# A change to a kernel

A Trainium2 kernel in Tile for eight cores. Each change is traced through the code before it is run; then its result is given, and at the end why.

## The inputs

From the reference program:

~~~python
kernel_name = 'mk_prb_d1_jaxref_r4_488456'
_drawn_inputs = setup_float32
def setup_float32(seed: int=0):
    np.random.seed(seed)
    _w = jnp.asarray
    def _L0_attn_setup():
        import jax, jax.numpy as jnp
        import numpy as np
        B, L, D = (4, 1024, 256)
        LN_EPS = 1e-05
        SCAN_EPS = 1e-08
        key = jax.random.key(0)
        ks = jax.random.split(key, 5)
        s = 1.0 / np.sqrt(D)
        return {'X': jax.random.normal(ks[0], (B, L, D), dtype=jnp.float32), 'Wa': jax.random.normal(ks[1], (D, D), dtype=jnp.float32) * s, 'ba': jnp.zeros((D,), dtype=jnp.float32), 'Wb': jax.random.normal(ks[2], (D, D), dtype=jnp.float32) * s, 'bb': jnp.zeros((D,), dtype=jnp.float32), 'Wc': jax.random.normal(ks[3], (D, D), dtype=jnp.float32) * s, 'bc': jnp.zeros((D,), dtype=jnp.float32), 'gamma': jnp.ones((D,), dtype=jnp.float32), 'beta': jnp.zeros((D,), dtype=jnp.float32), 'h0': jax.random.normal(ks[4], (1, D), dtype=jnp.float32)}
    _L0_attn_in = _L0_attn_setup()
    def _L0_ffn_setup():
        import jax, jax.numpy as jnp
        import numpy as np
        EMB = 256
        FF = 4 * EMB
        def _ternary(w):
            scale = jnp.maximum(jnp.mean(jnp.abs(w)), 1e-08)
            w_t = jnp.clip(jnp.round(w / scale), -1.0, 1.0)
            return w + jax.lax.stop_gradient(w_t - w)
        key = jax.random.key(0)
        kx, k1, k2, kb1, kb2 = jax.random.split(key, 5)
        x = jax.random.normal(kx, (4, 512, EMB), dtype=jnp.float32)
        lim1 = 1.0 / np.sqrt(EMB)
        lim2 = 1.0 / np.sqrt(FF)
        W1 = jax.random.uniform(k1, (FF, EMB), jnp.float32, -lim1, lim1)
        b1 = jax.random.uniform(kb1, (FF,), jnp.float32, -lim1, lim1)
        W2 = jax.random.uniform(k2, (EMB, FF), jnp.float32, -lim2, lim2)
        b2 = jax.random.uniform(kb2, (EMB,), jnp.float32, -lim2, lim2)
        return {'x': x, 'W1': W1, 'b1': b1, 'W2': W2, 'b2': b2}
    _L0_ffn_in = _L0_ffn_setup()
    _d = {'L0_attn_X': _L0_attn_in['X'], 'L0_attn_Wa': _L0_attn_in['Wa'], 'L0_attn_ba': _L0_attn_in['ba'], 'L0_attn_Wb': _L0_attn_in['Wb'], 'L0_attn_bb': _L0_attn_in['bb'], 'L0_attn_Wc': _L0_attn_in['Wc'], 'L0_attn_bc': _L0_attn_in['bc'], 'L0_attn_gamma': _L0_attn_in['gamma'], 'L0_attn_beta': _L0_attn_in['beta'], 'L0_attn_h0': _L0_attn_in['h0'], 'L0_ffn_W1': _L0_ffn_in['W1'], 'L0_ffn_b1': _L0_ffn_in['b1'], 'L0_ffn_W2': _L0_ffn_in['W2'], 'L0_ffn_b2': _L0_ffn_in['b2']}
    _x0 = _d['L0_attn_X']
    _d['L0_attn_X'] = jax.random.normal(jax.random.fold_in(jax.random.key(0), 1), (4, 1024, 256), dtype=_x0.dtype)
    del _x0
    return _d
def setup_float32(seed=0):
    import zlib
    import numpy as np
    out = dict(_drawn_inputs(seed))
    spreads = {'L0_attn_ba': (0.0, 0.8),
     'L0_attn_bb': (0.0, 2.0),
     'L0_attn_bc': (0.0, 2.0),
     'L0_attn_gamma': (1.0, 0.6),
     'L0_attn_beta': (0.0, 0.8)}
    factors = {'L0_attn_Wa': 8.0,
     'L0_attn_Wb': 8.0,
     'L0_attn_Wc': 8.0,
     'L0_attn_h0': 39.373,
     'L0_ffn_b1': 24.272,
     'L0_ffn_b2': 64.0}
    for name, (base, spread) in spreads.items():
        noise = np.random.default_rng([zlib.crc32(name.encode()), seed]).standard_normal(out[name].shape)
        drawn = base * np.exp(spread * noise) if base else spread * noise
        out[name] = jnp.asarray(drawn.astype(out[name].dtype))
    for name, factor in factors.items():
        out[name] = (out[name] * factor).astype(out[name].dtype)
    return out
def setup_inputs():
    return {k: jnp.asarray(v).astype(jnp.bfloat16) for k, v in setup_float32(0).items()}
~~~

## The kernel

This version passes the check below.

~~~python
import math
import concourse.tile as tile
from concourse import masks, mybir
from concourse.replica_groups import get_cc_xor_peer_info
EPS = 1e-5
SCAN_EPS = 1e-8
HALF_NEG_LN_SCAN_EPS = -0.5 * math.log(SCAN_EPS)
ALL = ("core_a", "core_b", "hbm")
def input_shard_spec():
    return {
        "L0_attn_X": (("core_a", "core_b"), "hbm", None),
        "L0_attn_Wb": (ALL, None),
        "L0_attn_Wc": (ALL, None),
        "L0_ffn_W1": (ALL, None),
        "L0_ffn_W2": (None, ALL),
    }
def kernel(tc, ins, outs):
    nc = tc.nc
    dt = mybir.dt
    bf, f32, u16, i16 = dt.bfloat16, dt.float32, dt.uint16, dt.int16
    A = mybir.AluOpType
    AF = mybir.ActivationFunctionType
    AX = mybir.AxisListType
    ET = mybir.EngineType
    x_in = ins["L0_attn_X"]
    out = outs[0]
    with (
        tc.sbuf_pool(name="sb", bufs=1) as sb,
        tc.psum_pool(name="ps", bufs=1) as ps,
    ):
        every = sb.tile([128, 2, 4, 4, 256], bf, name="every")
        parts = sb.tile([128, 8, 2], f32, name="parts")
        wbc = sb.tile([128, 2, 2, 8, 32], bf, name="wbc")
        wall = [sb.tile([128, 8, 256], bf, name=f"wall{i}") for i in range(2)]
        cin = [sb.tile([128, 1], f32, name=f"cin{e}") for e in range(2)]
        hin = [sb.tile([128, 1], f32, name=f"hin{e}") for e in range(2)]
        remote = [t[:] for t in (every, parts, wbc, *wall, *cin, *hin)]
        with (
            tc.manual_schedule(engines={ET.PE, ET.DVE, ET.Activation, ET.Pool, ET.SP}),
            tc.collective(replica_groups=[list(range(8))], shared_outs=remote, sems=14) as cc,
        ):
            s_part, s_bc = cc.sems[0], cc.sems[1]
            s_w, s_c, s_h, s_out = cc.sems[2:4], cc.sems[4:6], cc.sems[6:8], cc.sems[8:12]
            s_sent, s_mine = cc.sems[12], cc.sems[13]
            n_sent = nc.gpsimd.remote_dma_broadcast_local_sem_inc
            def to(arm, xor):
                pi = get_cc_xor_peer_info(arm.logical, xor)
                return dict(pid=pi.peer_pid, routing_id=pi.peer_routing_id, dma_engine_mask=pi.peer_dma_mask)
            def engines_to(arm, xor):
                return bin(get_cc_xor_peer_info(arm.logical, xor).peer_dma_mask).count("1")
            def engines_from(arm, xor):
                return bin(get_cc_xor_peer_info(arm.logical ^ xor, xor).peer_dma_mask).count("1")
            x = sb.tile([128, 4, 256], bf, name="x")
            xr = x_in[0].rearrange("(j p) d -> p j d", p=128)
            nc.sync.dma_start(out=x[:, 0:2, :], in_=xr[:, 0:2, :])
            nc.scalar.dma_start(out=x[:, 2:4, :], in_=xr[:, 2:4, :])
            wraw = sb.tile([128, 512], bf, name="wraw")
            nc.sync.dma_start(out=wraw[:, 0:256], in_=ins["L0_ffn_W1"][:, :])
            nc.scalar.dma_start(out=wraw[:, 256:512].rearrange("p (t f) -> p t f", t=2), in_=ins["L0_ffn_W2"].rearrange("(t p) f -> p t f", p=128))
            wna = sb.tile([128, 2, 256], bf, name="wna")
            nc.sync.dma_start(out=wna[:], in_=ins["L0_attn_Wa"].rearrange("(t p) d -> p t d", p=128))
            bcraw = sb.tile([64, 256], bf, name="bcraw")
            vA = sb.tile([6, 128], bf, name="vA")
            vB = sb.tile([12, 128], bf, name="vB")
            rows = sb.tile([1, 256], bf, name="rows")
            b2 = sb.tile([128, 256], bf, name="b2")
            def vec(eng, dst, name, row, n):
                src = ins[name]
                src = src[0] if len(src.shape) == 2 else src
                eng.dma_start(out=dst[row : row + n, :], in_=src.rearrange("(r c) -> r c", c=128))
            vec(nc.sync, vA, "L0_attn_gamma", 0, 2)
            vec(nc.sync, vA, "L0_attn_beta", 2, 2)
            vec(nc.sync, vA, "L0_attn_ba", 4, 2)
            nc.sync.dma_start(out=bcraw[0:32, :], in_=ins["L0_attn_Wb"][:, :])
            nc.sync.dma_start(out=bcraw[32:64, :], in_=ins["L0_attn_Wc"][:, :])
            nc.gpsimd.dma_start(out=b2[:], in_=ins["L0_ffn_b2"].rearrange("(o d) -> o d", o=1).broadcast_to([128, 256]))
            onesb = sb.tile([128, 128], bf, name="onesb")
            nc.vector.memset(onesb[:], 1.0)
            ident = sb.tile([128, 128], bf, name="ident")
            masks.make_identity(nc, ident[:])
            mhalf = sb.tile([128, 1], f32, name="mhalf")
            nc.vector.memset(mhalf[:], -0.5)
            ones = sb.tile([128, 128], f32, name="ones")
            nc.vector.memset(ones[:], 1.0)
            zeros = sb.tile([128, 512], f32, name="zeros")
            nc.vector.memset(zeros[:], 0.0)
            junk = sb.tile([128, 1], f32, name="junk")
            nc.scalar.activation(junk[:], mhalf[:], AF.Softplus)
            half = sb.tile([128, 128], bf, name="half")
            nc.gpsimd.tensor_scalar(out=half[:], in0=ident[:], scalar1=0.5, scalar2=None, op0=A.mult)
            cc.wait_entry_barrier(synchronizes=remote)
            nc.sync.dma_start(out=rows[:], in_=ins["L0_attn_bb"].rearrange("(o d) -> o d", o=1))
            vec(nc.sync, vB, "L0_attn_h0", 0, 2)
            vec(nc.sync, vB, "L0_attn_bc", 2, 2)
            vec(nc.sync, vB, "L0_ffn_b1", 4, 8)
            def bank(i, shape, dtype, name):
                return ps.tile(shape, dtype, tag=f"b{i}", bufs=1, name=name)
            warm = bank(5, [128, 512], f32, "warm")
            def keep_warm(n):
                for _ in range(n):
                    nc.tensor.matmul(warm[:], lhsT=onesb[:], rhs=onesb[:, None, :].broadcast_to([128, 4, 128]), start=True, stop=True)
            keep_warm(7)
            st = sb.tile([128, 4, 6], f32, name="st")
            mv = sb.tile([128, 4, 2], f32, name="mv")
            vz = sb.tile([128, 4], f32, name="vz")
            vx = sb.tile([128, 4], f32, name="vx")
            rz = sb.tile([128, 4], f32, name="rz")
            rx = sb.tile([128, 4], f32, name="rx")
            mz = sb.tile([128, 1], f32, name="mz")
            z = [sb.tile([128, 256], bf, name=f"z{j}") for j in range(4)]
            xn = [sb.tile([128, 256], bf, name=f"xn{j}") for j in range(4)]
            r = [sb.tile([128, 2, 256], f32, name=f"r{c}") for c in range(2)]
            xb = [sb.tile([128, 2, 256], f32, name=f"xb{c}") for c in range(2)]
            def add_b2(c):
                for jj in range(2):
                    nc.gpsimd.tensor_tensor(out=xb[c][:, jj, :], in0=x[:, 2 * c + jj, :], in1=b2[:], op=A.add)
            def bn_stats(j):
                nc.vector.bn_stats(out=st[:, j, :], in_=x[:, j, :])
            def bn_aggr(j):
                nc.vector.bn_aggr(out=mv[:, j, :], in_=st[:, j : j + 1, :])
            def rstd_z(g):
                sl = slice(2 * g, 2 * g + 2)
                nc.vector.tensor_scalar(out=vz[:, sl], in0=mv[:, sl, 1], scalar1=1.0 + EPS, scalar2=EPS * EPS, op0=A.mult, op1=A.add)
                nc.gpsimd.tensor_tensor(out=rz[:, sl], in0=vz[:, sl], in1=mhalf[:].broadcast_to([128, 2]), op=A.pow)
            def norm(eng, dst, j, rs):
                eng.tensor_scalar(out=dst[:], in0=x[:, j, :], scalar1=mv[:, j, 0:1], scalar2=rs[:, j : j + 1], op0=A.subtract, op1=A.mult)
            part = sb.tile([128, 2], f32, name="part")
            aw = sb.tile([128, 512], bf, name="aw")
            add_b2(0)
            bn_stats(0)
            bn_stats(1)
            bn_aggr(0)
            bn_aggr(1)
            bn_stats(2)
            rstd_z(0)
            bn_stats(3)
            bn_aggr(2)
            nc.vector.tensor_scalar(out=aw[:].bitcast(u16), in0=wraw[:].bitcast(u16), scalar1=0x7FFF, scalar2=None, op0=A.bitwise_and)
            bn_aggr(3)
            tw = bank(4, [128, 512], bf, "tw")
            for k in range(4):
                nc.tensor.transpose(tw[:, k * 128 : (k + 1) * 128], wraw[:, k * 128 : (k + 1) * 128], ident[:])
            twa = bank(6, [128, 2, 256], bf, "twa")
            for k in range(2):
                for e in range(2):
                    nc.tensor.transpose(twa[:, k, e * 128 : (e + 1) * 128], wna[:, e, k * 128 : (k + 1) * 128], ident[:])
            sums = bank(3, [128, 4], f32, "sums")
            for i in range(2):
                for k in range(2):
                    nc.tensor.matmul(sums[:, i : i + 1], lhsT=aw[:, (2 * i + k) * 128 : (2 * i + k + 1) * 128], rhs=onesb[:, 0:1], start=k == 0, stop=k == 1)
            waT = sb.tile([128, 2, 256], bf, name="waT")
            nc.scalar.copy(part[:], sums[:, 0:2])
            nc.scalar.copy(waT[:], twa[:])
            tbc = bank(7, [128, 2, 64], bf, "tbc")
            for k in range(2):
                nc.tensor.transpose(tbc[:, k, :], bcraw[:, k * 128 : (k + 1) * 128], ident[0:64, 0:64])
            mbc = sb.tile([128, 2, 2, 32], bf, name="mbc")
            nc.scalar.copy(mbc[:].rearrange("p k w f -> p k (w f)"), tbc[:])
            tvA = bank(0, [128, 6], bf, "tvA")
            nc.tensor.transpose(tvA[:], vA[:], ident[0:6, 0:6])
            vAT = sb.tile([128, 6], f32, name="vAT")
            keep_warm(2)
            rstd_z(1)
            nc.vector.tensor_scalar(out=vx[:], in0=mv[:, :, 1], scalar1=EPS, scalar2=None, op0=A.add)
            cc.remote_dma_broadcast_einops(parts[:], part[:], remote_sem=s_part, repeat="R p f -> S p R f", local_sem=s_sent)
            norm(nc.vector, z[0], 0, rz)
            norm(nc.vector, z[1], 1, rz)
            nc.gpsimd.tensor_tensor(out=rx[:], in0=vx[:], in1=mhalf[:].broadcast_to([128, 4]), op=A.pow)
            cc.remote_dma_broadcast_einops(wbc[:], mbc[:], remote_sem=s_bc, repeat="R p k w f -> S p k w R f", local_sem=s_sent)
            nc.vector.scalar_tensor_tensor(out=mz[:], in0=mv[:, 3, 0:1], scalar=-1.0, in1=rz[:, 3:4], op0=A.mult, op1=A.mult)
            norm(nc.vector, z[2], 2, rz)
            nc.scalar.activation(z[3][:], x[:, 3, :], AF.Identity, bias=mz[:], scale=rz[:, 3:4])
            nc.vector.tensor_copy(vAT[:], tvA[:])
            gam, bet, ba = vAT[:, 0:2], vAT[:, 2:4], vAT[:, 4:6]
            bah = sb.tile([128, 2, 2], f32, name="bah")
            nc.vector.tensor_scalar(out=bah[:, 0, :], in0=ba, scalar1=-1.0, scalar2=None, op0=A.mult)
            nc.vector.tensor_scalar(out=bah[:, 1, :], in0=ba, scalar1=0.5, scalar2=None, op0=A.mult)
            zT = [sb.tile([128, 512], bf, name=f"zT{k}") for k in range(2)]
            tz = [bank(6 + k, [128, 512], bf, f"tz{k}") for k in range(2)]
            tvB = bank(1, [128, 12], bf, "tvB")
            vBT = sb.tile([128, 12], f32, name="vBT")
            h0, bc, b1 = vBT[:, 0:2], vBT[:, 2:4], vBT[:, 4:12]
            for j in range(4):
                for k in range(2):
                    nc.tensor.transpose(tz[k][:, j * 128 : (j + 1) * 128], z[j][:, k * 128 : (k + 1) * 128], ident[:])
                if j == 1:
                    nc.tensor.transpose(tvB[:], vB[:], ident[0:12, 0:12])
            nc.vector.tensor_copy(vBT[:], tvB[:])
            cc.wait_inc(s_part, 16, acquire=[parts[:]])
            tot = sb.tile([128, 2], f32, name="tot")
            nc.vector.tensor_reduce(out=tot[:], in_=parts[:].rearrange("p r w -> p w r"), op=A.add, axis=AX.X)
            keep_warm(1)
            nc.tensor.matmul(sums[:, 2:4], lhsT=ones[:], rhs=tot[:], start=True, stop=True)
            keep_warm(2)
            nc.vector.tensor_scalar(out=zT[0][:], in0=tz[0][:], scalar1=gam[:, 0:1], scalar2=bet[:, 0:1], op0=A.mult, op1=A.add)
            nc.scalar.activation(zT[1][:], tz[1][:], AF.Identity, bias=bet[:, 1:2], scale=gam[:, 1:2])
            pa = [bank(e, [128, 512], f32, f"pa{e}") for e in range(2)]
            for k in range(2):
                for e in range(2):
                    nc.tensor.matmul(pa[e][:], lhsT=waT[:, k, e * 128 : (e + 1) * 128], rhs=zT[k][:], start=k == 0, stop=k == 1)
            keep_warm(2)
            sc = sb.tile([128, 2], f32, name="sc")
            nc.vector.tensor_scalar(out=sc[:], in0=sums[:, 2:4], scalar1=1.0 / 262144.0, scalar2=1e-8, op0=A.mult, op1=A.max)
            norm(nc.gpsimd, xn[0], 0, rx)
            norm(nc.gpsimd, xn[1], 1, rx)
            inv = sb.tile([128, 2], f32, name="inv")
            norm(nc.vector, xn[2], 2, rx)
            nc.vector.reciprocal(inv[:], sc[:])
            q = [sb.tile([128, 256], i16, name=f"q{i}") for i in range(2)]
            wt = [sb.tile([128, 256], bf, name=f"wt{i}") for i in range(2)]
            def send_w(i):
                cc.remote_dma_broadcast_einops(wall[i][:], wt[i][:], remote_sem=s_w[i], repeat="R p f -> S p R f", local_sem=s_sent)
            def scale_w(i):
                nc.vector.tensor_scalar(out=q[i][:], in0=tw[:, 256 * i : 256 * i + 256], scalar1=inv[:, i : i + 1], scalar2=1.0, op0=A.mult, op1=A.min)
            def clip_w(i):
                nc.vector.tensor_scalar(out=wt[i][:], in0=q[i][:], scalar1=-1.0, scalar2=None, op0=A.max)
            scale_w(0)
            scale_w(1)
            clip_w(0)
            norm(nc.vector, xn[3], 3, rx)
            clip_w(1)
            send_w(0)
            cs, sp = [], []
            spsum = sb.tile([128, 2], f32, name="spsum")
            msg = sb.tile([128, 2], f32, name="msg")
            for e in range(2):
                t = sb.tile([128, 512], f32, name=f"sp{e}")
                nc.scalar.activation(t[:], pa[e][:], AF.Softplus, bias=bah[:, 0, e : e + 1], scale=-1.0, accum_out=spsum[:, e : e + 1])
                sp.append(t)
                nc.gpsimd.tensor_scalar(out=msg[:, e : e + 1], in0=spsum[:, e : e + 1], scalar1=-0.5, scalar2=HALF_NEG_LN_SCAN_EPS, op0=A.mult, op1=A.add)
                for arm in tc.SwitchCoreId([ET.Pool], n=128):
                    if arm.logical % 2 == 0:
                        cc.remote_dma(cin[e][:], msg[:, e : e + 1], remote_sem=s_c[e], local_sem=s_mine, **to(arm, 1))
                        cc.wait_inc(s_mine, engines_to(arm, 1), acquire_for_writing=[msg[:, e : e + 1]])
                        nc.gpsimd.memset(cin[e][:], HALF_NEG_LN_SCAN_EPS)
                        nc.gpsimd.tensor_scalar(out=hin[e][:], in0=h0[:, e : e + 1], scalar1=2.0, scalar2=None, op0=A.mult)
                    else:
                        cc.wait_inc(s_c[e], engines_from(arm, 1), acquire=[cin[e][:]])
            nc.scalar.activation(junk[:], mhalf[:], AF.Gelu)
            send_w(1)
            cc.wait_inc(s_bc, 16, acquire=[wbc[:]])
            onesr = onesb[0:1, None, :].broadcast_to([1, 4, 128])
            def project(w, name, banks, bias, e):
                t = bank(banks[e], [128, 512], f32, f"{name}{e}")
                for k in range(2):
                    nc.tensor.matmul(t[:], lhsT=wbc[:, k, w, 4 * e : 4 * e + 4, :].rearrange("p r f -> p (r f)"), rhs=zT[k][:], start=k == 0, stop=k == 1 and not bias)
                if bias:
                    nc.tensor.matmul(t[:], lhsT=rows[:, e * 128 : (e + 1) * 128], rhs=onesr, start=False, stop=True)
                return t
            tx = bank(6, [128, 2, 512], bf, "tx")
            for j in (2, 3, 0, 1):
                for k in range(2):
                    nc.tensor.transpose(tx[:, k, j * 128 : (j + 1) * 128], xn[j][:, k * 128 : (k + 1) * 128], ident[:])
            pb = [project(0, "pb", (2, 3), True, e) for e in range(2)]
            pc = [project(1, "pc", (4, 1), False, 0)]
            xT = sb.tile([128, 2, 512], bf, name="xT")
            for e in range(2):
                c = sb.tile([128, 512], f32, name=f"cs{e}")
                nc.vector.tensor_tensor_scan(c[:], sp[e][:], zeros[:], 0.0, A.add, A.add)
                cs.append(c)
                if e == 0:
                    nc.vector.tensor_copy(xT[:], tx[:])
            for i in range(2):
                cc.wait_inc(s_w[i], 16, acquire=[wall[i][:]])
            hT = [sb.tile([128, 8, 256], bf, name=f"hT{c}") for c in range(2)]
            acc = [None, None]
            ph = {}
            def ffn1(p):
                c, g = divmod(p, 4)
                ph[p] = bank((7, 0, 5, 7, 0, 5, 2, 3)[p], [128, 2, 256], f32, f"ph{p}")
                for i in range(2):
                    for k in range(2):
                        nc.tensor.matmul(ph[p][:, i, :], lhsT=wall[0][:, 2 * g + i, k * 128 : (k + 1) * 128], rhs=xT[:, k, c * 256 : (c + 1) * 256], start=k == 0, stop=k == 1)
            def gelu(p):
                c, g = divmod(p, 4)
                for i in range(2):
                    f = 2 * g + i
                    nc.scalar.activation(hT[c][:, f, :], ph[p][:, i, :], AF.Gelu, bias=b1[:, f : f + 1])
            def ffn2(p):
                c, g = divmod(p, 4)
                if g == 0:
                    acc[c] = bank(6 + c, [128, 2, 256], f32, f"acc{c}")
                for i in range(2):
                    for jj in range(2):
                        nc.tensor.matmul(acc[c][:, jj, :], lhsT=hT[c][:, 2 * g + i, jj * 128 : (jj + 1) * 128], rhs=wall[1][:, 2 * g + i, :], start=g + i + jj == 0, stop=False, skip_group_check=True)
            def add_y(c):
                for e in range(2):
                    for jj in range(2):
                        j = 2 * c + jj
                        nc.tensor.matmul(acc[c][:, jj, e * 128 : (e + 1) * 128], lhsT=y_sb[e][:, j * 128 : (j + 1) * 128], rhs=half[:], start=False, stop=e == 1, skip_group_check=True)
            a_sb, w_sb, u_sb, h_sb = {}, {}, {}, {}
            def tanh_a(e):
                t = sb.tile([128, 512], f32, name=f"ta{e}")
                nc.scalar.activation(t[:], pa[e][:], AF.Tanh, bias=bah[:, 1, e : e + 1], scale=0.5)
                a_sb[e] = sb.tile([128, 512], f32, name=f"a{e}")
                nc.gpsimd.tensor_scalar(out=a_sb[e][:], in0=t[:], scalar1=0.5, scalar2=0.5, op0=A.mult, op1=A.add)
            def tanh_w(e):
                w_sb[e] = sb.tile([128, 512], f32, name=f"tw{e}")
                nc.scalar.activation(w_sb[e][:], cs[e][:], AF.Tanh, bias=cin[e][:], scale=-0.5)
            def residual(c):
                for jj in range(2):
                    j = 2 * c + jj
                    nc.gpsimd.tensor_tensor(out=r[c][:, jj, :], in0=xb[c][:, jj, :], in1=xn[j][:], op=A.add)
            def scan_h(e):
                u_sb[e] = sb.tile([128, 512], f32, name=f"u{e}")
                nc.vector.scalar_tensor_tensor(out=u_sb[e][:], in0=w_sb[e][:], scalar=1.0, in1=pb[e][:], op0=A.add, op1=A.mult)
                h_sb[e] = sb.tile([128, 512], f32, name=f"h{e}")
                for arm in tc.SwitchCoreId([ET.Pool], n=128):
                    if arm.logical % 2:
                        cc.wait_inc(s_h[e], engines_from(arm, 1), acquire=[hin[e][:]])
                nc.vector.tensor_tensor_scan(h_sb[e][:], a_sb[e][:], u_sb[e][:], hin[e][:], A.mult, A.add)
                for arm in tc.SwitchCoreId([ET.Pool], n=128):
                    if arm.logical % 2 == 0:
                        cc.remote_dma(hin[e][:], h_sb[e][:, 511:512], remote_sem=s_h[e], local_sem=s_mine, **to(arm, 1))
                        if e == 0:
                            cc.wait_inc(s_mine, engines_to(arm, 1), acquire_for_writing=[h_sb[e][:]])
            tanh_a(0)
            tanh_w(0)
            ffn1(0)
            ffn1(1)
            scan_h(0)
            gelu(0)
            tanh_a(1)
            tanh_w(1)
            ffn1(2)
            ffn2(0)
            gelu(1)
            pc.append(project(1, "pc", (4, 1), False, 1))
            ffn1(3)
            ffn2(1)
            add_b2(1)
            residual(0)
            gelu(2)
            ffn1(4)
            ffn2(2)
            gelu(3)
            ffn1(5)
            ffn2(3)
            pcs = sb.tile([128, 512], f32, name="pcs")
            nc.scalar.activation(pcs[:], pc[0][:], AF.Identity, bias=bc[:, 0:1])
            y_sb = [sb.tile([128, 512], bf, name=f"y{e}") for e in range(2)]
            residual(1)
            scan_h(1)
            for c in range(2):
                sl = slice(256 * c, 256 * c + 256)
                nc.gpsimd.tensor_tensor(out=y_sb[0][:, sl], in0=pcs[:, sl], in1=h_sb[0][:, sl], op=A.mult)
                nc.vector.scalar_tensor_tensor(out=y_sb[1][:, sl], in0=pc[1][:, sl], scalar=bc[:, 1:2], in1=h_sb[1][:, sl], op0=A.add, op1=A.mult)
            fo = [sb.tile([128, 2, 256], bf, name=f"fo{c}") for c in range(2)]
            gelu(4)
            ffn2(4)
            gelu(5)
            ffn1(6)
            ffn2(5)
            gelu(6)
            ffn1(7)
            add_y(0)
            nc.vector.tensor_tensor(out=fo[0][:], in0=acc[0][:], in1=r[0][:], op=A.add)
            ffn2(6)
            gelu(7)
            ffn2(7)
            add_y(1)
            nc.vector.tensor_tensor(out=fo[1][:], in0=acc[1][:], in1=r[1][:], op=A.add)
            cc.wait_inc(s_sent, 4 * n_sent, acquire_for_writing=[part[:], mbc[:], wt[0][:], wt[1][:]], block_collective=True)
            ov = out.rearrange("b (h j p) d -> h p b j d", h=2, p=128)
            for arm in tc.SwitchCoreId([ET.Pool, ET.SP], n=128):
                rank = arm.logical % 8
                if rank != 0:
                    if rank % 2 == 0:
                        cc.wait_inc(s_mine, engines_to(arm, 1), acquire_for_writing=[h_sb[1][:]])
                    for c in range(2):
                        sl = slice(2 * c, 2 * c + 2)
                        cc.remote_dma(every[:, rank % 2, rank // 2, sl, :], fo[c][:], remote_sem=s_out[2 * (rank % 2) + c], local_sem=s_mine, **to(arm, rank))
                        cc.wait_inc(s_mine, engines_to(arm, rank), acquire_for_writing=[fo[c][:]], block_collective=c == 1)
                else:
                    cc.wait_inc(s_mine, engines_to(arm, 1), acquire_for_writing=[h_sb[1][:]], block_collective=True)
                    for c in range(2):
                        sl = slice(2 * c, 2 * c + 2)
                        nc.sync.dma_start(out=ov[0][:, 0, sl, :], in_=fo[c][:])
                        for h in range(2):
                            n = sum(engines_from(arm, 2 * b + h) for b in range(4) if 2 * b + h)
                            cc.wait_inc(s_out[2 * h + c], n, acquire=[every[:, h, :, sl, :]])
                            for b in range(4):
                                if 2 * b + h:
                                    nc.sync.dma_start(out=ov[h][:, b, sl, :], in_=every[:, h, b, sl, :])
~~~

## The check

Each version is built for the chip and then run in the instruction-level simulator with its race detector on. The run must end, and the outputs must be finite and agree with the reference within bounds. A version can fail by a data race, a semaphore race, a deadlock, NaN or inf, wrong values, a read of memory that it has not written, or a refusal by the build. The simulator fills memory that was never written with NaN and refuses most reads of bytes that still belong to an earlier tile. Tile gives a tile its slot at its first write; tiles of one tag take their slots in the order in which the code first writes them, while other ready work may be reordered; a deadlock over slots is found when the kernel is built.

## Change 1, to the kernel above

~~~diff
--- before.py
+++ after.py
@@ -37,11 +37,11 @@
         remote = [t[:] for t in (every, parts, wbc, *wall, *cin, *hin)]
         with (
             tc.manual_schedule(engines={ET.PE, ET.DVE, ET.Activation, ET.Pool, ET.SP}),
-            tc.collective(replica_groups=[list(range(8))], shared_outs=remote, sems=14) as cc,
+            tc.collective(replica_groups=[list(range(8))], shared_outs=remote, sems=15) as cc,
         ):
             s_part, s_bc = cc.sems[0], cc.sems[1]
             s_w, s_c, s_h, s_out = cc.sems[2:4], cc.sems[4:6], cc.sems[6:8], cc.sems[8:12]
-            s_sent, s_mine = cc.sems[12], cc.sems[13]
+            s_sent, s_mine, s_fin = cc.sems[12:15]
             n_sent = nc.gpsimd.remote_dma_broadcast_local_sem_inc
             def to(arm, xor):
                 pi = get_cc_xor_peer_info(arm.logical, xor)
@@ -126,7 +126,6 @@
                 eng.tensor_scalar(out=dst[:], in0=x[:, j, :], scalar1=mv[:, j, 0:1], scalar2=rs[:, j : j + 1], op0=A.subtract, op1=A.mult)
             part = sb.tile([128, 2], f32, name="part")
             aw = sb.tile([128, 512], bf, name="aw")
-            add_b2(0)
             bn_stats(0)
             bn_stats(1)
             bn_aggr(0)
@@ -185,6 +184,7 @@
                     nc.tensor.transpose(tz[k][:, j * 128 : (j + 1) * 128], z[j][:, k * 128 : (k + 1) * 128], ident[:])
                 if j == 1:
                     nc.tensor.transpose(tvB[:], vB[:], ident[0:12, 0:12])
+                    keep_warm(1)
             nc.vector.tensor_copy(vBT[:], tvB[:])
             cc.wait_inc(s_part, 16, acquire=[parts[:]])
             tot = sb.tile([128, 2], f32, name="tot")
@@ -236,6 +236,7 @@
                         nc.gpsimd.tensor_scalar(out=hin[e][:], in0=h0[:, e : e + 1], scalar1=2.0, scalar2=None, op0=A.mult)
                     else:
                         cc.wait_inc(s_c[e], engines_from(arm, 1), acquire=[cin[e][:]])
+                        cc.wait_inc(s_h[e], engines_from(arm, 1), acquire=[hin[e][:]])
             nc.scalar.activation(junk[:], mhalf[:], AF.Gelu)
             send_w(1)
             cc.wait_inc(s_bc, 16, acquire=[wbc[:]])
@@ -305,31 +306,33 @@
                 u_sb[e] = sb.tile([128, 512], f32, name=f"u{e}")
                 nc.vector.scalar_tensor_tensor(out=u_sb[e][:], in0=w_sb[e][:], scalar=1.0, in1=pb[e][:], op0=A.add, op1=A.mult)
                 h_sb[e] = sb.tile([128, 512], f32, name=f"h{e}")
-                for arm in tc.SwitchCoreId([ET.Pool], n=128):
-                    if arm.logical % 2:
-                        cc.wait_inc(s_h[e], engines_from(arm, 1), acquire=[hin[e][:]])
                 nc.vector.tensor_tensor_scan(h_sb[e][:], a_sb[e][:], u_sb[e][:], hin[e][:], A.mult, A.add)
+            def send_h(e):
                 for arm in tc.SwitchCoreId([ET.Pool], n=128):
                     if arm.logical % 2 == 0:
                         cc.remote_dma(hin[e][:], h_sb[e][:, 511:512], remote_sem=s_h[e], local_sem=s_mine, **to(arm, 1))
                         if e == 0:
                             cc.wait_inc(s_mine, engines_to(arm, 1), acquire_for_writing=[h_sb[e][:]])
+            add_b2(0)
             tanh_a(0)
             tanh_w(0)
+            residual(0)
             ffn1(0)
             ffn1(1)
             scan_h(0)
+            send_h(0)
             gelu(0)
             tanh_a(1)
             tanh_w(1)
+            add_b2(1)
+            scan_h(1)
+            send_h(1)
             ffn1(2)
             ffn2(0)
             gelu(1)
             pc.append(project(1, "pc", (4, 1), False, 1))
             ffn1(3)
             ffn2(1)
-            add_b2(1)
-            residual(0)
             gelu(2)
             ffn1(4)
             ffn2(2)
@@ -339,46 +342,59 @@
             pcs = sb.tile([128, 512], f32, name="pcs")
             nc.scalar.activation(pcs[:], pc[0][:], AF.Identity, bias=bc[:, 0:1])
             y_sb = [sb.tile([128, 512], bf, name=f"y{e}") for e in range(2)]
-            residual(1)
-            scan_h(1)
             for c in range(2):
                 sl = slice(256 * c, 256 * c + 256)
                 nc.gpsimd.tensor_tensor(out=y_sb[0][:, sl], in0=pcs[:, sl], in1=h_sb[0][:, sl], op=A.mult)
                 nc.vector.scalar_tensor_tensor(out=y_sb[1][:, sl], in0=pc[1][:, sl], scalar=bc[:, 1:2], in1=h_sb[1][:, sl], op0=A.add, op1=A.mult)
+            residual(1)
             fo = [sb.tile([128, 2, 256], bf, name=f"fo{c}") for c in range(2)]
+            ov = out.rearrange("b (h j p) d -> h p b j d", h=2, p=128)
+            def finish(c):
+                add_y(c)
+                nc.vector.tensor_tensor(out=fo[c][:], in0=acc[c][:], in1=r[c][:], op=A.add)
+            def send(arm, c):
+                rank = arm.logical % 8
+                cc.remote_dma(every[:, rank % 2, rank // 2, 2 * c : 2 * c + 2, :], fo[c][:], remote_sem=s_out[2 * (rank % 2) + c], local_sem=s_fin, **to(arm, rank))
+            def sent(arm, c):
+                cc.wait_inc(s_fin, engines_to(arm, arm.logical % 8), acquire_for_writing=[fo[c][:]], block_collective=c == 1)
+            def store(arm, h, c):
+                sl = slice(2 * c, 2 * c + 2)
+                if h == 0:
+                    nc.sync.dma_start(out=ov[0][:, 0, sl, :], in_=fo[c][:])
+                n = sum(engines_from(arm, 2 * b + h) for b in range(4) if 2 * b + h)
+                cc.wait_inc(s_out[2 * h + c], n, acquire=[every[:, h, :, sl, :]])
+                for b in range(4):
+                    if 2 * b + h:
+                        nc.sync.dma_start(out=ov[h][:, b, sl, :], in_=every[:, h, b, sl, :])
+            def finish_first(half_):
+                for arm in tc.SwitchCoreId([ET.PE, ET.DVE, ET.Pool, ET.SP], n=128):
+                    if arm.logical % 2 == half_:
+                        finish(0)
+                        if arm.logical % 8:
+                            send(arm, 0)
+                            sent(arm, 0)
+                    if arm.logical % 8 == 0:
+                        store(arm, half_, 0)
             gelu(4)
             ffn2(4)
             gelu(5)
             ffn1(6)
+            finish_first(0)
             ffn2(5)
             gelu(6)
             ffn1(7)
-            add_y(0)
-            nc.vector.tensor_tensor(out=fo[0][:], in0=acc[0][:], in1=r[0][:], op=A.add)
             ffn2(6)
+            finish_first(1)
             gelu(7)
             ffn2(7)
-            add_y(1)
-            nc.vector.tensor_tensor(out=fo[1][:], in0=acc[1][:], in1=r[1][:], op=A.add)
+            finish(1)
             cc.wait_inc(s_sent, 4 * n_sent, acquire_for_writing=[part[:], mbc[:], wt[0][:], wt[1][:]], block_collective=True)
-            ov = out.rearrange("b (h j p) d -> h p b j d", h=2, p=128)
             for arm in tc.SwitchCoreId([ET.Pool, ET.SP], n=128):
-                rank = arm.logical % 8
-                if rank != 0:
-                    if rank % 2 == 0:
-                        cc.wait_inc(s_mine, engines_to(arm, 1), acquire_for_writing=[h_sb[1][:]])
-                    for c in range(2):
-                        sl = slice(2 * c, 2 * c + 2)
-                        cc.remote_dma(every[:, rank % 2, rank // 2, sl, :], fo[c][:], remote_sem=s_out[2 * (rank % 2) + c], local_sem=s_mine, **to(arm, rank))
-                        cc.wait_inc(s_mine, engines_to(arm, rank), acquire_for_writing=[fo[c][:]], block_collective=c == 1)
+                if arm.logical % 2 == 0:
+                    cc.wait_inc(s_mine, engines_to(arm, 1), acquire_for_writing=[h_sb[1][:]], block_collective=True)
+                if arm.logical % 8:
+                    send(arm, 1)
+                    sent(arm, 1)
                 else:
-                    cc.wait_inc(s_mine, engines_to(arm, 1), acquire_for_writing=[h_sb[1][:]], block_collective=True)
-                    for c in range(2):
-                        sl = slice(2 * c, 2 * c + 2)
-                        nc.sync.dma_start(out=ov[0][:, 0, sl, :], in_=fo[c][:])
-                        for h in range(2):
-                            n = sum(engines_from(arm, 2 * b + h) for b in range(4) if 2 * b + h)
-                            cc.wait_inc(s_out[2 * h + c], n, acquire=[every[:, h, :, sl, :]])
-                            for b in range(4):
-                                if 2 * b + h:
-                                    nc.sync.dma_start(out=ov[h][:, b, sl, :], in_=every[:, h, b, sl, :])
+                    store(arm, 0, 1)
+                    store(arm, 1, 1)
~~~

### Trace

1. Hunks in order, without judgement.
 - `sems=15`, `s_fin = cc.sems[14]`: a new semaphore.
 - `add_b2(0)` moves from the start to just before `tanh_a(0)`; it writes xb[0] on Pool.
 - `keep_warm(1)` is added after the `tvB` transpose; it writes `warm`, bank 5.
 - In the `msg` loop, the odd arm gains `cc.wait_inc(s_h[e], ..., acquire=[hin[e][:]])`.
 - `scan_h` loses that wait; `send_h` is split out with the even core's remote DMA.
 - `residual(0)`, `add_b2(1)` and `scan_h(1)` move earlier; `residual(1)` moves after the y products.
 - `finish`, `send`, `sent`, `store` and `finish_first` replace the tail. fo[0] now leaves from two switches over PE, DVE, Pool and SP, and fo sends use s_fin instead of s_mine.

2. Semaphore list. `cc.sems[12:15]` gives three names: s_sent=12, s_mine=13, s_fin=14. With `sems=15` the indices 0 to 14 exist. The earlier slices end at 11, so nothing overlaps.

3. `keep_warm(1)` inside the transpose loop. It writes `warm` in bank 5, which keeps its tile until ph2 is first written in `ffn1(2)`, later on PE. Both operands are `onesb`, set by a memset near the top. The shape is [128,512] fp32, one bank. Legal and harmless.

4. xb[0] is written by `add_b2(0)`, and its only reader `residual(0)` stands three calls later. `residual(0)` also reads xn[0] and xn[1], written on Pool by `norm(nc.gpsimd, ...)` earlier. `add_b2(1)` precedes `residual(1)`, and r[1] is read only by `finish(1)`. Every byte is written before it is read. Each op has SBUF operands only, so Pool may run it.

5. The moved s_h wait. Which engine runs it? In the passing version it stood inside `tc.SwitchCoreId([ET.Pool], n=128)`, a switch that names only Pool, although the consumer of hin is DVE. The new place is again a switch naming only Pool. So the wait sits on Pool's stream. `tc.manual_schedule(engines={... ET.Pool ...})` lists Pool, so its written order is taken as its order.

6. Pool's stream on an odd core around that place, by hand:
 - `send_w(0)`.
 - e=0: msg[0] op, wait s_c[0], wait s_h[0].
 - e=1: msg[1] op, wait s_c[1], wait s_h[1].
 - `send_w(1)`.
 - wait s_bc for 16, then wait s_w[0] for 16 and s_w[1] for 16.
 
 s_c[0] is incremented by the even peer's `cc.remote_dma(cin[e][:], ...)` in its own e=0 trip. That needs only the peer's softplus accumulator, so it arrives.

7. Who increments s_h[0]? Only `cc.remote_dma(hin[e][:], h_sb[e][:, 511:512], remote_sem=s_h[e], ...)` in `send_h(0)` on the even peer. Its Pool stream:
 - e=0 and e=1 arms: cin sends, s_mine waits, memset of cin, hin computed from h0. None of these wait on the odd core's later work.
 - `send_w(1)`.
 - wait s_bc 16; every core sent its mbc before the `msg` loop, so this is met.
 - `for i in range(2): cc.wait_inc(s_w[i], 16, acquire=[wall[i][:]])`.
 - `add_b2(0)`, the Pool part of `tanh_a(0)`, `residual(0)`, and only then `send_h(0)`.

8. Is s_w[0] met on the even core? All eight cores run `send_w(0)` before the loop, so yes. Is s_w[1]? The awaited 16 is the full count for wall[1]: `repeat="R p f -> S p R f"` fills eight slots, one per core, and the passing version takes 16 as everyone's arrival. The four odd cores issue `send_w(1)` only after their waits on s_h[0] and s_h[1]. Before those waits, odd cores have contributed nothing to any s_w[1].

9. The ring this makes: odd Pool holds at s_h[0] until the even Pool issues `send_h(0)`. Even Pool holds at s_w[1] until the odd Pool issues `send_w(1)`. Odd Pool has `send_w(1)` behind s_h[0]. Every core pair has the same shape, so no other core can release it. In the version before, the odd core's s_h wait stood in `scan_h(0)`, after `send_w(1)` and after its s_w waits, so the edge from s_h back to `send_w(1)` did not exist.

10. Can something break it? One question is whether the s_w wait is on Pool. It is written outside any switch with the same `cc.wait_inc`, with no engine argument, and the same call inside Pool-only switches must be Pool's. The last `wait_inc(s_sent, ...)` has the same form. Another question is whether later Pool work may pass the wait. The Trainium skill's PSUM page describes the GpSimdE queue as strict FIFO, so a send written behind a blocked wait does not overtake it. The s_h wait also cannot be met early: hin is a zero-count start, and no other line increments s_h.

11. The remaining places, briefly. `send` and `sent` use s_fin with one send in flight: c=0 is waited in `finish_first`, c=1 at the end, so counts do not mix. Even cores keep only `send_h(1)` outstanding on s_mine until the final wait. `finish(0)` runs once per core, since `arm.logical % 2 == half_` is true for one half. At `finish_first(0)`, acc[0] in bank 6 is complete because ffn2(0) to ffn2(3) precede it on PE. ph6 uses bank 2 after `scan_h(0)` has read pb[0], and ph7 uses bank 3 after `scan_h(1)` has read pb[1].

12. Core 0's `store(arm, 0, 0)` holds its Pool for s_out[0] from ranks 2, 4 and 6, which send in their own `finish_first(0)`. They need nothing more from core 0's Pool at that point: all weights were broadcast earlier. `store(arm, 1, 0)` waits on odd ranks, which send in `finish_first(1)`. No second ring shows there. fo[0] on core 0 is written by DVE before SP stores it.

13. Weighing. Step 9 closes a ring on every schedule, before any output is formed: odd Pool stops at s_h[0], even Pool at s_w[1]. No race or wrong value in the other hunks comes ahead of it. The only doubt is the engine that carries the unswitched s_w waits, and the printed lines point to Pool. The forecast is a hang.

Verdict before the run: it deadlocks (chance of passing: 5 in 100).

### Result

The version passed the check.

## Why change 1 passed

A near version failed with a semaphore race:

~~~text
concourse.bass_interp.WorkerRaceCondition: Worker process crashed during simulation: 1 (exit code 1), 3 (exit code 1), 5 (exit code 1), 7 (exit code 1)
Worker 1 raised bass_rust.SemaphoreRace: Pool (I-4263) waits for semaphore $114 collective_13_88 >= 48, which can be met by Pool (I-307) (incremented it to 16), Pool (I-695) (incremented it to 32), Pool (I-1129) (incremented it to 48) and also by Pool (I-695) (incremented it to 32), Pool (I-1129) (incremented it to 48), Pool (I-1270) (incremented it to 64): on hardware the wait may pass after either.
(The other workers' errors are in this exception's `raised`, and on stderr.)
~~~

From that version to this one:

~~~diff
--- before.py
+++ after.py
@@ -38,9 +38,9 @@
         with (
             tc.manual_schedule(engines={ET.PE, ET.DVE, ET.Activation, ET.Pool, ET.SP}),
-            tc.collective(replica_groups=[list(range(8))], shared_outs=remote, sems=14) as cc,
+            tc.collective(replica_groups=[list(range(8))], shared_outs=remote, sems=15) as cc,
         ):
             s_part, s_bc = cc.sems[0], cc.sems[1]
             s_w, s_c, s_h, s_out = cc.sems[2:4], cc.sems[4:6], cc.sems[6:8], cc.sems[8:12]
-            s_sent, s_mine = cc.sems[12], cc.sems[13]
+            s_sent, s_mine, s_fin = cc.sems[12:15]
             n_sent = nc.gpsimd.remote_dma_broadcast_local_sem_inc
             def to(arm, xor):
@@ -355,7 +355,7 @@
             def send(arm, c):
                 rank = arm.logical % 8
-                cc.remote_dma(every[:, rank % 2, rank // 2, 2 * c : 2 * c + 2, :], fo[c][:], remote_sem=s_out[2 * (rank % 2) + c], local_sem=s_mine, **to(arm, rank))
+                cc.remote_dma(every[:, rank % 2, rank // 2, 2 * c : 2 * c + 2, :], fo[c][:], remote_sem=s_out[2 * (rank % 2) + c], local_sem=s_fin, **to(arm, rank))
             def sent(arm, c):
-                cc.wait_inc(s_mine, engines_to(arm, arm.logical % 8), acquire_for_writing=[fo[c][:]], block_collective=c == 1)
+                cc.wait_inc(s_fin, engines_to(arm, arm.logical % 8), acquire_for_writing=[fo[c][:]], block_collective=c == 1)
             def store(arm, h, c):
                 sl = slice(2 * c, 2 * c + 2)
@@ -392,5 +392,5 @@
             for arm in tc.SwitchCoreId([ET.Pool, ET.SP], n=128):
                 if arm.logical % 2 == 0:
-                    cc.wait_inc(s_mine, engines_to(arm, 1), acquire_for_writing=[h_sb[1][:]], block_collective=arm.logical % 8 == 0)
+                    cc.wait_inc(s_mine, engines_to(arm, 1), acquire_for_writing=[h_sb[1][:]], block_collective=True)
                 if arm.logical % 8:
                     send(arm, 1)
~~~

The feared ring does not exist. `cc.wait_inc(s_h[e], engines_from(arm, 1), acquire=[hin[e][:]])` has no `block_collective=True`, so it executes nothing: it only declares a count that the semaphore will gain. Later accesses of `hin[e]` wait, chiefly the DVE `tensor_tensor_scan`. The odd core's `send_w(1)` goes out. The even core's `s_w` waits likewise bind the readers of `wall[i]`, and `send_h(0)` depends on `h_sb[0]`, which needs neither `wall`.

The place that could break is the semaphore of the `fo` sends. The near version kept `local_sem=s_mine` there. Its message, from workers 1, 3, 5 and 7, shows Pool (I-4263) waiting for `collective_13_88 >= 48` and two sets of three increments reaching it: I-307, I-695, I-1129, or I-695, I-1129, I-1270. Even cores send `cin` and `hin` twice each on `s_mine`, so likely the four increments are these sends, the last of them the `send_h(1)` that is not yet announced; where arms announce different totals, the join pads the others up to the largest. The message does not map the ids to lines.

With `local_sem=s_fin`, `s_mine` gains no `fo` completions on any core, nor a join pad for them. On `s_fin` the executed wait, `block_collective=c == 1`, comes after both sends and asks for all that was announced on it so far, any join pad included, which is reached only when both sends have completed. On even cores the final blocking `s_mine` wait asks for all four sends. The rule deciding the near failure is in its message: a wait must not be reachable by different increments.

On a chip. No chip run of this version is shown, and a pass in the simulator leaves that open.

The trace in hindsight. Steps 5 and 6 went wrong, and steps 7 to 10 and 13 inherit it: "wait s_c[0], wait s_h[0]" were put on Pool's stream as executed instructions. Step 5 inferred this from `SwitchCoreId([ET.Pool], n=128)`. The printed calls suggested otherwise: each names the buffers it protects through `acquire=` or `acquire_for_writing=`, and only a few carry `block_collective=True`, a flag that would be pointless if every wait already blocked.

Step 11 is also false where it says c=0 "is waited in `finish_first`": that wait is only declared, on some cores both sends may be in flight, and the sum at c=1 keeps the count sound. Its claim that even cores keep only `send_h(1)` outstanding on `s_mine` is false for the same reason: the waits after the `cin` sends and `send_h(0)` are only declared, so all four sends may be in flight until the final blocking wait. It called the counts unmixed without asking why `s_fin` had been split from `s_mine`, the real risk. Step 12's "holds its Pool" is wrong too; the SP stores that read `every` wait. Step 10's FIFO rule is true of GpSimdE, but no executed wait stands there.

To carry over. When a `cc.wait_inc` moves ahead of sends, check whether it has `block_collective=True` before drawing a ring through Pool. When switch arms send different numbers of messages on one local semaphore, check that each executed wait asks for a count only one set of increments can give.
